# A change to a kernel

A Trainium2 kernel in Tile for eight cores. Each change is traced through the code before it is run; then its result is given, and at the end why.

## The inputs

From the reference program:

~~~python
kernel_name = 'mk_macaron_d1_jaxref_r8_432e40'
_drawn_inputs = setup_float32
def setup_float32(seed: int=0):
    np.random.seed(seed)
    _w = jnp.asarray
    def _L0_attn_setup():
        import jax, jax.numpy as jnp
        import numpy as np
        B, S = (2, 128)
        HIDDEN = 256
        NUM_K, NUM_V = (16, 32)
        DK, DV = (128, 128)
        KCONV = 4
        EPS = 1e-06
        KEY_DIM = NUM_K * DK
        VAL_DIM = NUM_V * DV
        RATIO = NUM_V // NUM_K
        def _l2norm(x):
            return x * jax.lax.rsqrt(jnp.sum(x * x, axis=-1, keepdims=True) + 1e-06)
        key = jax.random.key(0)
        ks = jax.random.split(key, 8)
        sc = lambda k, shape, s=0.02: jax.random.normal(k, shape, jnp.float32) * s
        return {'hidden_states': jax.random.normal(ks[0], (B, S, HIDDEN), jnp.float32), 'W_qkvz': sc(ks[1], (HIDDEN, 2 * KEY_DIM + 2 * VAL_DIM)), 'W_ba': sc(ks[2], (HIDDEN, 2 * NUM_V)), 'conv_weight': sc(ks[3], (2 * KEY_DIM + VAL_DIM, KCONV), 0.1), 'A_log': jnp.log(jax.random.uniform(ks[4], (NUM_V,), jnp.float32, 0.001, 16.0)), 'dt_bias': jnp.ones((NUM_V,), jnp.float32), 'norm_weight': jnp.ones((DV,), jnp.float32), 'W_out': sc(ks[5], (VAL_DIM, HIDDEN))}
    _L0_attn_in = _L0_attn_setup()
    def _L0_ffn_setup():
        import jax, jax.numpy as jnp
        import numpy as np
        E = 8
        TOP_K = 2
        D = 256
        M = 896
        B, S = (2, 256)
        key = jax.random.key(0)
        kx, kg, k1, k2, k3 = jax.random.split(key, 5)
        x = jax.random.normal(kx, (B, S, D), dtype=jnp.float32)
        gate_w = jax.random.normal(kg, (D, E), dtype=jnp.float32) / np.sqrt(D)
        w1 = jax.random.normal(k1, (E, D, M), dtype=jnp.float32) / np.sqrt(D)
        w2 = jax.random.normal(k2, (E, M, D), dtype=jnp.float32) / np.sqrt(M)
        w3 = jax.random.normal(k3, (E, D, M), dtype=jnp.float32) / np.sqrt(D)
        return {'x': x, 'gate_w': gate_w, 'w1': w1, 'w2': w2, 'w3': w3}
    _L0_ffn_in = _L0_ffn_setup()
    _d = {'L0_attn_hidden_states': _L0_attn_in['hidden_states'], 'L0_attn_W_qkvz': _L0_attn_in['W_qkvz'], 'L0_attn_W_ba': _L0_attn_in['W_ba'], 'L0_attn_conv_weight': _L0_attn_in['conv_weight'], 'L0_attn_A_log': _L0_attn_in['A_log'], 'L0_attn_dt_bias': _L0_attn_in['dt_bias'], 'L0_attn_norm_weight': _L0_attn_in['norm_weight'], 'L0_attn_W_out': _L0_attn_in['W_out'], 'L0_ffn_gate_w': _L0_ffn_in['gate_w'], 'L0_ffn_w1': _L0_ffn_in['w1'], 'L0_ffn_w2': _L0_ffn_in['w2'], 'L0_ffn_w3': _L0_ffn_in['w3']}
    _x0 = _d['L0_attn_hidden_states']
    _d['L0_attn_hidden_states'] = jax.random.normal(jax.random.fold_in(jax.random.key(0), 1), (8, 256, 256), dtype=_x0.dtype)
    del _x0
    return _d
def setup_float32(seed=0):
    import zlib
    import numpy as np
    out = dict(_drawn_inputs(seed))
    spreads = {'L0_attn_dt_bias': (1.0, 0.6), 'L0_attn_norm_weight': (1.0, 0.6)}
    factors = {'L0_attn_W_ba': 8.0, 'L0_attn_A_log': 4.494}
    for name, (base, spread) in spreads.items():
        noise = np.random.default_rng([zlib.crc32(name.encode()), seed]).standard_normal(out[name].shape)
        drawn = base * np.exp(spread * noise) if base else spread * noise
        out[name] = jnp.asarray(drawn.astype(out[name].dtype))
    for name, factor in factors.items():
        out[name] = (out[name] * factor).astype(out[name].dtype)
    return out
def setup_inputs():
    return {k: jnp.asarray(v).astype(jnp.bfloat16) for k, v in setup_float32(0).items()}
~~~

## The kernel

This version passes the check below. Parts that the changes do not touch are left out, as marked.

~~~python
import numpy as np
import ml_dtypes
import concourse.bass as bass
import concourse.tile as tile
from concourse import mybir
F = mybir.dt.float32
B = mybir.dt.bfloat16
U32 = mybir.dt.uint32
I32 = mybir.dt.int32
OP = mybir.AluOpType
AF = mybir.ActivationFunctionType
AX = mybir.AxisListType
CAP = 96
NE = 8
NRES = 2
NEG = -30000.0
def input_shard_spec():
    return {"L0_attn_hidden_states": (("core_a", "core_b", "hbm"), None, None)}
def _consts():
    p = np.arange(128)[:, None]
    f = np.arange(128)[None, :]
    ident = (p == f)
# ... lines 23 to 28 left out
    eye16 = np.tile(np.eye(16).reshape(1, 256), (128, 1))
    blob = np.concatenate([ident, tri_s, tri_i, ones, negm, m1, m2, eye16, -1.0 * (p >= 64), (p % 32) == f[:, :32]], axis=1)
    return blob.astype(ml_dtypes.bfloat16)
def kernel(tc: tile.TileContext, ins: dict, outs: list) -> None:
    nc = tc.nc
    PE, V, S, G, SY = nc.tensor, nc.vector, nc.scalar, nc.gpsimd, nc.sync
    hid = ins["L0_attn_hidden_states"]
    wq, wba, cwt = ins["L0_attn_W_qkvz"], ins["L0_attn_W_ba"], ins["L0_attn_conv_weight"]
    alog, dtb, nw, wo = ins["L0_attn_A_log"], ins["L0_attn_dt_bias"], ins["L0_attn_norm_weight"], ins["L0_attn_W_out"]
    gw, w1, w2, w3 = ins["L0_ffn_gate_w"], ins["L0_ffn_w1"], ins["L0_ffn_w2"], ins["L0_ffn_w3"]
    out = outs[0]
    ctab = nc.inline_tensor(_consts())
    itab = nc.inline_tensor(np.tile(np.concatenate([np.arange(CAP) - 512.0, np.arange(8)])[None, :], (128, 1)).astype(np.float32))
    with tc.sbuf_pool(name="const", bufs=1) as cp, tc.sbuf_pool(name="wts", bufs=1) as wp:
        x0b = cp.tile([128, 2, 256], B, name="x0b")
        SY.dma_start(out=x0b[:], in_=hid[0].rearrange("(b p) d -> p b d", p=128))
        cst = cp.tile([128, 1057], B, name="cst")
        SY.dma_start(out=cst[:], in_=ctab[:])
        gwt = cp.tile([128, 2, 8], B, name="gwt")
        SY.dma_start(out=gwt[:], in_=gw[:, :].rearrange("(k p) e -> p k e", p=128))
        iot = cp.tile([128, CAP + 8], F, name="iot")
        SY.dma_start(out=iot[:], in_=itab[:])
        ident, tri_s, tri_i, ones, negm = (cst[:, 128 * i:128 * i + 128] for i in range(5))
        lm1, lm2, eye16, ind = cst[:, 640:704], cst[:, 704:768], cst[:, 768:1024], cst[0:96, 1025:1057]
        iota = iot[:, 0:CAP]
        iota8 = iot[:, CAP:CAP + 8]
        cwr = cp.tile([64, 512], B, name="cwr")
        SY.dma_start(out=cwr[:], in_=cwt[:, :].rearrange("(b p) j -> b (p j)", p=128))
        def load_expert(pool, e, eng):
            a = pool.tile([128, 2, 896], B, name=f"w1_{e}")
            eng.dma_start(out=a[:], in_=w1[e].rearrange("(k p) m -> p k m", p=128))
            c = pool.tile([128, 2, 896], B, name=f"w3_{e}")
            eng.dma_start(out=c[:], in_=w3[e].rearrange("(k p) m -> p k m", p=128))
            b = pool.tile([128, 7, 256], B, name=f"w2_{e}")
            eng.dma_start(out=b[:], in_=w2[e].rearrange("(k p) d -> p k d", p=128))
            return a, b, c
        resident = [load_expert(wp, e, SY) for e in range(NRES)]
        wbat = cp.tile([128, 2, 64], B, name="wbat")
        alb = cp.tile([128, 32], B, name="alb")
        dtt = cp.tile([128, 32], B, name="dtt")
        nwb = cp.tile([128, 1], B, name="nwb")
        def load_small():
            SY.dma_start(out=wbat[:], in_=wba[:, :].rearrange("(k p) e -> p k e", p=128))
            SY.dma_start(out=alb[:], in_=alog[:].rearrange("(o n) -> o n", o=1).to_broadcast([128, 32]))
            SY.dma_start(out=dtt[:], in_=dtb[:].rearrange("(o n) -> o n", o=1).to_broadcast([128, 32]))
            SY.dma_start(out=nwb[:], in_=nw[:].rearrange("(p o) -> p o", o=1))
        xa = cp.tile([128, 2, 256], F, name="xa")
        xb = cp.tile([128, 2, 256], F, name="xb")
        xc = cp.tile([128, 2, 256], B, name="xc")
        def rsqrt(dst, src, tmp):
            V.tensor_scalar(dst.bitcast(I32), src.bitcast(I32), -0.5, 1597463007.0, OP.mult, OP.add)
            for _ in range(2):
                V.tensor_tensor(tmp, dst, dst, OP.mult)
                V.scalar_tensor_tensor(tmp, tmp, -0.5, src, OP.mult, OP.mult)
                V.scalar_tensor_tensor(dst, tmp, 1.5, dst, OP.add, OP.mult)
        def layernorm(x, pool, psp, tag, bufs=1, tpool=None):
            st = pool.tile([128, 2, 6], F, name="ln_st", tag="ln_st")
            mv = pool.tile([128, 2, 2], F, name="ln_mv", tag="ln_mv")
            rs = pool.tile([128, 2, 1], F, name="ln_rs", tag="ln_rs")
            xn = (tpool or pool).tile([128, 2, 256], F, name="ln_xn", tag="oz" if tpool else "ln_xn")
            hi = (tpool or pool).tile([128, 2, 256], B, name="ln_hi", tag="ozT" if tpool else "ln_hi")
            lo = (tpool or pool).tile([128, 2, 256], B, name="ln_lo", tag="ozT" if tpool else "ln_lo")
# ... lines 91 to 93 left out
            vv = pool.tile([128, 2, 1], F, name="ln_vv", tag="ln_vv")
            V.tensor_scalar(vv[:], mv[:, :, 1:2], 1e-5, None, OP.add)
            tm = pool.tile([128, 2, 1], F, name="ln_tm", tag="ln_tm")
            rsqrt(rs[:], vv[:], tm[:])
            for b in range(2):
                V.tensor_scalar(xn[:, b], x[:, b], mv[:, b, 0:1], rs[:, b], OP.subtract, OP.mult)
            V.tensor_copy(hi[:], xn[:])
            V.tensor_tensor(lo[:], xn[:], hi[:], OP.subtract)
            xT = pool.tile([128, 2, 2, 256], B, name="ln_xT", tag="ln_xT")
            for s, src in ((0, hi), (1, lo)):
                tp = psp.tile([128, 2, 256], B, name="ln_tp", tag=tag, bufs=bufs)
# ... lines 105 to 109 left out
                else:
                    S.activation(xT[:, s], tp[:], AF.Copy)
            return hi, xT
        def overflow(fp, hp, psp, x, hi, pos, wt, cni, wts):
            w1t, w2t, w3t = wts
            n = nc.values_load(cni[0:1, 0:1], engines=[mybir.EngineType.PE, mybir.EngineType.Activation, mybir.EngineType.Pool], min_val=0, max_val=256)
            with tc.If(n > CAP):
                for c0, e in ((c0, e) for c0 in range(CAP, 256, CAP) for e in range(NE)):
                    Po = fp.tile([128, 2, CAP], B, name="Po", tag="Po")
                    Pv = fp.tile([128, 2, CAP], B, name="Pv", tag="Pv")
                    for b in range(2):
                        G.tensor_scalar(Po[:, b], iota, float(c0), pos[:, b, e:e + 1], OP.add, OP.is_equal)
                        G.tensor_tensor(Pv[:, b], Po[:, b], wt[:, b, e:e + 1].to_broadcast([128, CAP]), OP.mult)
                    go = psp.tile([128, 2, CAP], F, name="go", tag="misc")
                    for k in range(2):
                        for b in range(2):
                            PE.matmul(go[:, k], lhsT=hi[:, b, 128 * k:128 * k + 128], rhs=Po[:, b], start=(b == 0), stop=(b == 1))
                    xo = fp.tile([128, 2, CAP], B, name="xo", tag="xo")
                    S.activation(xo[:], go[:], AF.Copy)
                    hT = hp.tile([128, 7, CAP], B, name="hT", tag="hT")
                    sg = hp.tile([128, 7, CAP], B, name="sg", tag="sg")
                    for m0, mn in ((0, 4), (4, 3)):
                        p1 = psp.tile([128, 4, CAP], F, name="p1", tag="h", bufs=4)
                        p3 = psp.tile([128, 4, CAP], F, name="p3", tag="h", bufs=4)
                        for pp, wt_ in ((p1, w1t), (p3, w3t)):
                            for m in range(mn):
                                for k in range(2):
                                    PE.matmul(pp[:, m], lhsT=wt_[e][:, k, 128 * (m0 + m):128 * (m0 + m) + 128], rhs=xo[:, k], start=(k == 0), stop=(k == 1))
                        S.activation(sg[:, m0:m0 + mn], p1[:, 0:mn], AF.Silu)
                        S.activation(hT[:, m0:m0 + mn], p3[:, 0:mn], AF.Copy)
                        G.tensor_tensor(hT[:, m0:m0 + mn], hT[:, m0:m0 + mn], sg[:, m0:m0 + mn], OP.mult)
                    to = psp.tile([CAP, 256], B, name="to", tag="misc")
                    for b in range(2):
                        PE.transpose(to[:, 128 * b:128 * b + 128], Pv[:, b], ident)
                    PvT = fp.tile([CAP, 256], B, name="PvT", tag="PvT")
                    S.activation(PvT[:], to[:], AF.Copy)
                    yo = psp.tile([CAP, 256], F, name="yo", tag="y", bufs=1)
                    for m in range(7):
                        PE.matmul(yo[:], lhsT=hT[:, m], rhs=w2t[e][:, m], start=(m == 0), stop=(m == 6))
                    yb = fp.tile([CAP, 256], B, name="yb", tag="yb")
                    S.activation(yb[:], yo[:], AF.Copy)
                    for b in range(2):
                        co = psp.tile([128, 256], F, name="co", tag=f"cb{b}")
                        PE.matmul(co[:], lhsT=PvT[:, 128 * b:128 * b + 128], rhs=yb[:], start=True, stop=True)
                        cs = fp.tile([128, 256], F, name="cs", tag="cs")
                        S.activation(cs[:], co[:], AF.Copy)
                        G.tensor_tensor(x[:, b], x[:, b], cs[:], OP.add)
        def moe(x, xout, extra):
            with tc.sbuf_pool(name="ffn", bufs=1, reuse_waits="tile") as fp, tc.sbuf_pool(name="ffh", bufs=2, reuse_waits="tile") as hp, \
                    tc.psum_pool(name="fps", bufs=1, reuse_waits="tile") as psp:
                wts = resident + extra
                w1t, w2t, w3t = ([w[i] for w in wts] for i in range(3))
                hi, xT = layernorm(x, fp, psp, "misc")
                lg_ps = psp.tile([128, 2, 8], F, name="lg_ps", tag="misc")
                for b in range(2):
                    for i, (s, k) in enumerate([(0, 0), (0, 1), (1, 0), (1, 1)]):
                        PE.matmul(lg_ps[:, b], lhsT=xT[:, s, k, 128 * b:128 * b + 128], rhs=gwt[:, k], start=(i == 0), stop=(i == 3))
                lg = fp.tile([128, 2, 8], F, name="lg")
                V.tensor_copy(lg[:], lg_ps[:])
                mx = fp.tile([128, 2, 8], F, name="mx")
                ix = fp.tile([128, 2, 8], U32, name="ix")
                for b in range(2):
                    V.max(mx[:, b], lg[:, b])
                    V.max_index(ix[:, b], mx[:, b], lg[:, b])
                ixf = fp.tile([128, 2, 2], F, name="ixf")
                V.tensor_copy(ixf[:], ix[:, :, 0:2])
                df = fp.tile([128, 2, 1], F, name="df")
                V.tensor_tensor(df[:], mx[:, :, 0:1], mx[:, :, 1:2], OP.subtract)
                th = fp.tile([128, 2, 1], F, name="th")
                S.activation(th[:], df[:], AF.Tanh, scale=0.5)
                wgt = fp.tile([128, 2, 2], F, name="wgt")
                V.tensor_scalar(wgt[:, :, 0:1], th[:], 0.25, 0.25, OP.mult, OP.add)
                V.tensor_scalar(wgt[:, :, 1:2], th[:], -0.25, 0.25, OP.mult, OP.add)
                m1 = fp.tile([128, 2, 8], F, name="m1")
                m2 = fp.tile([128, 2, 8], F, name="m2")
                msk = fp.tile([128, 2, 8], B, name="msk")
                i8 = iota8[:, None, :].to_broadcast([128, 2, 8])
                V.tensor_tensor(m1[:], i8, ixf[:, :, 0:1].to_broadcast([128, 2, 8]), OP.is_equal)
                V.tensor_tensor(m2[:], i8, ixf[:, :, 1:2].to_broadcast([128, 2, 8]), OP.is_equal)
                V.tensor_tensor(msk[:], m1[:], m2[:], OP.add)
                ps_pos = psp.tile([128, 3, 8], F, name="ps_pos", tag="misc")
                for b in range(2):
                    PE.matmul(ps_pos[:, 2], lhsT=ones, rhs=msk[:, b], start=(b == 0), stop=(b == 1))
                PE.matmul(ps_pos[:, 0], lhsT=tri_s, rhs=msk[:, 0], start=True, stop=True)
                PE.matmul(ps_pos[:, 1], lhsT=ones, rhs=msk[:, 0], start=True, stop=False)
                PE.matmul(ps_pos[:, 1], lhsT=tri_s, rhs=msk[:, 1], start=False, stop=True)
                pos = fp.tile([128, 2, 8], F, name="pos")
                V.scalar_tensor_tensor(pos[:], msk[:], -512.0, ps_pos[:, 0:2], OP.mult, OP.add)
                Pm = fp.tile([128, 2, 8, CAP], B, name="Pm")
                for b in range(2):
                    V.tensor_tensor(Pm[:, b], iota[:, None, :].to_broadcast([128, 8, CAP]),
                                    pos[:, b, :, None].to_broadcast([128, 8, CAP]), OP.is_equal)
                G.tensor_tensor(m1[:], m1[:], wgt[:, :, 0:1].to_broadcast([128, 2, 8]), OP.mult)
                G.tensor_tensor(m2[:], m2[:], wgt[:, :, 1:2].to_broadcast([128, 2, 8]), OP.mult)
                wt = fp.tile([128, 2, 8], B, name="wt")
                G.tensor_tensor(wt[:], m1[:], m2[:], OP.add)
                Pw = fp.tile([128, 2, 8, CAP], B, name="Pw")
                for b in range(2):
                    G.tensor_tensor(Pw[:, b], Pm[:, b], wt[:, b, :, None].to_broadcast([128, 8, CAP]), OP.mult)
                cnf = fp.tile([128, 1], F, name="cnf")
                V.tensor_reduce(cnf[:], ps_pos[:, 2], AX.X, OP.max)
                cni = fp.tile([128, 1], I32, name="cni")
                V.tensor_copy(cni[:], cnf[:])
                overflow(fp, hp, psp, x, hi, pos, wt, cni, (w1t, w2t, w3t))
                xg = fp.tile([128, 2, 8 * CAP], B, name="xg")
                HW = 4 * CAP
                for hcol in range(2):
                    for k in range(2):
                        gp = psp.tile([128, HW], F, name="gp", tag="h", bufs=4)
                        for b in range(2):
                            PE.matmul(gp[:], lhsT=hi[:, b, 128 * k:128 * k + 128],
                                      rhs=Pm[:, b, 4 * hcol:4 * hcol + 4].rearrange("p e c -> p (e c)"), start=(b == 0), stop=(b == 1))
                        if k == 0:
                            V.tensor_copy(xg[:, k, HW * hcol:HW * hcol + HW], gp[:])
                        else:
                            S.activation(xg[:, k, HW * hcol:HW * hcol + HW], gp[:], AF.Copy)
                PwT = fp.tile([CAP, 8, 256], B, name="PwT")
                ye = fp.tile([CAP, 8, 256], B, name="ye")
                for e in range(NE):
                    sl = slice(CAP * e, CAP * e + CAP)
                    hT = hp.tile([128, 7, CAP], B, name="hT", tag="hT")
                    sg = hp.tile([128, 7, CAP], B, name="sg", tag="sg")
                    for m0, mn in ((0, 4), (4, 3)):
                        p1 = psp.tile([128, 4, CAP], F, name="p1", tag="h", bufs=4)
                        p3 = psp.tile([128, 4, CAP], F, name="p3", tag="h", bufs=4)
                        for m in range(mn):
                            for k in range(2):
                                PE.matmul(p1[:, m], lhsT=w1t[e][:, k, 128 * (m0 + m):128 * (m0 + m) + 128], rhs=xg[:, k, sl], start=(k == 0), stop=(k == 1))
                        for m in range(mn):
                            for k in range(2):
                                PE.matmul(p3[:, m], lhsT=w3t[e][:, k, 128 * (m0 + m):128 * (m0 + m) + 128], rhs=xg[:, k, sl], start=(k == 0), stop=(k == 1))
                        S.activation(sg[:, m0:m0 + mn], p1[:, 0:mn], AF.Silu)
                        V.tensor_tensor(hT[:, m0:m0 + mn], p3[:, 0:mn], sg[:, m0:m0 + mn], OP.mult)
                    tpw = psp.tile([CAP, 256], B, name="tpw", tag="misc")
                    for b in range(2):
                        PE.transpose(tpw[:, 128 * b:128 * b + 128], Pw[:, b, e], ident)
                    V.tensor_copy(PwT[:, e], tpw[:])
                    yp = psp.tile([CAP, 256], F, name="yp", tag="y", bufs=1)
                    for m in range(7):
                        PE.matmul(yp[:], lhsT=hT[:, m], rhs=w2t[e][:, m], start=(m == 0), stop=(m == 6))
                    S.activation(ye[:, e], yp[:], AF.Copy)
                for b in range(2):
                    cb = psp.tile([128, 256], F, name="cb", tag=f"cb{b}")
                    for e in range(NE):
                        PE.matmul(cb[:], lhsT=PwT[:, e, 128 * b:128 * b + 128], rhs=ye[:, e], start=(e == 0), stop=(e == NE - 1))
                    V.tensor_tensor(xout[:, b], cb[:], x[:, b], OP.add)
        with tc.psum_pool(name="cps", bufs=1, reuse_waits="tile") as cps:
            cwp = cps.tile([128, 4, 64], B, name="cwp")
            for j in range(4):
                PE.transpose(cwp[:, j], cwr[:].rearrange("b (p j) -> b j p", j=4)[:, j], ident[0:64, 0:64])
            cw = cp.tile([128, 4, 64], F, name="cw")
            V.tensor_copy(cw[:], cwp[:])
        with tc.sbuf_pool(name="wx1", bufs=1, side="right") as wx:
            extra = [load_expert(wx, e, SY) for e in range(NRES, NE)]
            load_small()
            G.tensor_copy(xb[:], x0b[:])
            moe(xb, xa, extra)
        with tc.sbuf_pool(name="ap", bufs=1, reuse_waits="tile") as ap, tc.sbuf_pool(name="a2", bufs=2, reuse_waits="tile") as a2, \
                tc.psum_pool(name="aps", bufs=1, reuse_waits="tile") as psp, \
                tc.tile_pool(name="scr", bufs=2, space=bass.MemoryType.DRAM) as dpool, \
                tc.tile_pool(name="zscr", bufs=1, space=bass.MemoryType.DRAM) as zpool:
            upg = tc.sbuf_pool(name="up", bufs=1, side="right", reuse_waits="tile")
            up = upg.__enter__()
            hi, xT = layernorm(xa, ap, psp, "a", 2, a2)
            Dm = up.tile([128, 16, 2, 2, 128], B, name="Dm")
            nwf = ap.tile([128, 1], F, name="nwf")
            V.tensor_copy(nwf[:], nwb[:])
            n4 = negm[:, None, :].to_broadcast([128, 4, 128])
            def decay(h):
                dp = psp.tile([128, 4, 128], F, name="dp", tag=("c0", "c1", "o0", "o1")[h % 4], bufs=1)
                for u in range(4):
                    v, c = u // 2, u % 2
                    hd = ind[:, 2 * h + v:2 * h + v + 1].to_broadcast([96, 128])
                    if h % 3 == 0:
                        PE.matmul(dp[:, u], lhsT=ident, rhs=negm, start=True, stop=False)
# ... lines 285 to 289 left out
                dc = a2.tile([128, 4, 128], F, name="dc", tag="oz", bufs=2)
                V.tensor_scalar(dc[:], dp[:], 0.0, None, OP.min)
                S.activation(Dm[:, h].rearrange("p v c i -> p (v c) i"), dc[:], AF.Exp)
            NY = 4
            ybuf = [up.tile([128, 4, 260], B, name=f"ysb{i}") for i in range(NY)]
            for i in range(NY):
                G.memset(ybuf[i][:, :, 0:3], 0.0)
            WS = 16512
            def diag(t):
                return t[:].rearrange("w (b x) -> (w b) x", x=2064)[:, 0:2048].rearrange("l (r c) -> l r c", c=128)[:, :, 0:16]
            ztile = a2.tile([128, 16, 128], B, name="X", tag="X", bufs=2)
            G.memset(ztile[:], 0.0)
            zscr = []
            for i in range(2):
                zscr.append([zpool.tile([16, WS], B, name=f"zscr{i}{x}") for x in range(2)])
                for x in range(2):
                    SY.dma_start(out=zscr[i][x][:, 0:16384].rearrange("w (p i) -> p w i", i=128), in_=ztile[:])
            Gs = []
            for i in range(2):
                g1 = ap.tile([128, 8, 4, 2, 16], B, name=f"G1_{i}")
                g2 = ap.tile([128, 8, 2, 2, 32], B, name=f"G2_{i}")
                g3 = ap.tile([128, 8, 64], B, name=f"G3_{i}")
# ... lines 312 to 314 left out
            nm3 = ap.tile([128, 1], F, name="nm3")
            V.tensor_copy(nm3[:], cst[:, 1024:1025])
            def proj(h, which, eng):
                if which == 0:
                    Wh = up.tile([128, 2, 512], B, name="Wh", tag="Wh", bufs=3)
                    SY.dma_start(out=Wh[:], in_=wq[:, 768 * h:768 * h + 512].rearrange("(k p) m -> p k m", p=128))
                    proj.W[h] = Wh
                Wh = proj.W[h]
                y = ybuf[h % NY]
                yp = psp.tile([128, 2, 256], F, name="yp", tag="a", bufs=2)
# ... lines 325 to 331 left out
                else:
                    S.activation(dst, yp[:], AF.Copy)
            proj.W = {}
            ba = psp.tile([128, 2, 64], F, name="ba", tag="a", bufs=2)
# ... lines 336 to 338 left out
            z = ap.tile([128, 2, 2, 32], F, name="gz")
            ba4 = ba[:].rearrange("p c (h r) -> p c h r", r=4)
            for c in range(2):
                V.tensor_tensor(z[:, 0, c].rearrange("p (h r) -> p h r", r=2), ba4[:, c, :, 2:4],
                                dtt[:].rearrange("p (h r) -> p h r", r=2), OP.add)
                V.tensor_scalar(z[:, 1, c].rearrange("p (h r) -> p h r", r=2), ba4[:, c, :, 0:2], -1.0, None, OP.mult)
            az = ap.tile([128, 2, 2, 32], F, name="az")
            V.scalar_tensor_tensor(az[:], z[:], -1.0, z[:], OP.mult, OP.max)
            S.activation(az[:], az[:], AF.Exp, scale=-1.0)
            S.activation(az[:], az[:], AF.Ln, bias=1.0)
            sp = ap.tile([128, 2, 2, 32], F, name="sp")
            V.scalar_tensor_tensor(sp[:], z[:], 0.0, az[:], OP.max, OP.add)
            ea = ap.tile([128, 32], F, name="ea")
            S.activation(ea[:], alb[:], AF.Exp)
            gg = ap.tile([128, 2, 32], F, name="gg")
            V.tensor_tensor(gg[:], sp[:, 0], ea[:, None, :].to_broadcast([128, 2, 32]), OP.mult)
            V.tensor_scalar(gg[:], gg[:], -1.0, -88.0, OP.mult, OP.max)
            gs = ap.tile([128, 2, 2, 32], B, name="gs")
            V.tensor_copy(gs[:, 0], gg[:])
            V.tensor_tensor(gs[:, 1], gg[:], gs[:, 0], OP.subtract)
            gc = psp.tile([128, 2, 32], F, name="gc", tag="a", bufs=2)
            for s in range(2):
                PE.matmul(gc[:], lhsT=tri_i, rhs=gs[:, s], start=(s == 0), stop=(s == 1))
            GB = ap.tile([128, 2, 2, 32], F, name="GB")
            V.tensor_copy(GB[:, 0], gc[:])
            V.scalar_tensor_tensor(GB[:, 1], gc[:], -1.0, sp[:, 1], OP.mult, OP.subtract)
            GS = ap.tile([128, 2, 2, 3, 32], B, name="GS")
# ... lines 366 to 369 left out
            gt = psp.tile([96, 2, 2, 128], B, name="gt", tag="a", bufs=2)
# ... lines 371 to 373 left out
            GT = ap.tile([96, 2, 2, 128], B, name="GT")
            V.tensor_copy(GT[:], gt[:])
            eG = ap.tile([128, 32], F, name="eG")
            S.activation(eG[:], gc[:, 1], AF.Exp)
            nG = ap.tile([128, 32], F, name="nG")
# ... lines 379 to 382 left out
            def hip(f):
                with tc.high_priority():
                    f()
            class Pair:
                pass
            def pair_steps(p):
# ... lines 389 to 393 left out
                H = (2 * p, 2 * p + 1)
                st = []
                def pre():
                    o.dg = []
                    for q, h in enumerate(H):
                        dg = up.tile([128, 4, 4, 128], B, name="dg", tag="dg", bufs=4)
                        for i, bk in enumerate([h, 16 + h, 32 + 2 * h, 33 + 2 * h]):
                            G.affine_select(out=dg[:, i], in_=cw[:, :, bk:bk + 1].to_broadcast([128, 4, 128]), pattern=[[0, 4], [1, 128]],
                                            compare_op=OP.is_equal, fill=0.0, base=0, channel_multiplier=-1)
                        o.dg.append(dg)
                st.append((-T, pre))
# ... lines 405 to 408 left out
                def convqk():
                    o.kq = [a2.tile([128, 2, 2, 128], B, name=f"kq{c}", tag=f"kq{c}", bufs=(2, 6)[c]) for c in range(2)]
                    o.sq = up.tile([128, 2, 2, 2, 128], B, name="sq", tag="sq", bufs=1)
                    for q, h in enumerate(H):
                        y = ybuf[h % NY]
                        qp = psp.tile([128, 2, 256], F, name="qp", tag="a", bufs=2)
                        for i in range(2):
                            for t in range(4):
                                PE.matmul(qp[:, 1 - i], lhsT=o.dg[q][:, i, t], rhs=y[:, i, t:t + 256], start=(t == 0), stop=(t == 3))
                        for c in range(2):
                            S.activation(o.kq[c][:, q], qp[:].rearrange("p k (c t) -> p k c t", c=2)[:, :, c], AF.Silu)
                            V.tensor_tensor(o.sq[:, q, c], o.kq[c][:, q], o.kq[c][:, q], OP.mult)
                st.append((tA[1], convqk))
                def convv():
                    o.vt = a2.tile([128, 2, 2, 256], B, name="vt", tag="vt", bufs=6)
                    for q, h in enumerate(H):
                        y = ybuf[h % NY]
                        vp = psp.tile([128, 2, 2, 128], F, name="vp", tag=("o0", "o1")[q] if p < EARLY else "a", bufs=1 if p < EARLY else 2)
                        for c in range(2):
                            for v in range(2):
                                for t in range(4):
                                    PE.matmul(vp[:, c, v], lhsT=y[:, 2 + v, 128 * c + t:128 * c + t + 128], rhs=o.dg[q][:, 2 + v, t], start=(t == 0), stop=(t == 3))
                        S.activation(o.vt[:, q], vp[:].rearrange("p c v d -> p c (v d)"), AF.Silu)
                st.append((tA[2], convv))
                def zproj():
                    o.zs = a2.tile([128, 2, 2, 256], B, name="zs", tag="zs", bufs=3)
                    for q in range(2):
                        zp = psp.tile([128, 2, 256], F, name="zp", tag=f"o{p % 2}", bufs=1)
                        for c in range(2):
                            for k in range(2):
                                PE.matmul(zp[:, c], lhsT=xT[:, 0, k, 128 * c:128 * c + 128], rhs=o.Wz[:, q, k], start=(k == 0), stop=(k == 1))
                        S.activation(o.zs[:, q], zp[:], AF.Silu)
                st.append((nb + 6, zproj))
                def ldz():
                    o.Wz = a2.tile([128, 2, 2, 256], B, name="Wz", tag="Wz", bufs=2)
                    for q, h in enumerate(H):
                        G.dma_start(out=o.Wz[:, q], in_=wq[:, 768 * h + 512:768 * h + 768].rearrange("(k p) m -> p k m", p=128))
                st.append((nb - 10, ldz))
                def norms():
                    np_ = psp.tile([128, 2, 2, 2], F, name="np", tag="c0" if p < EARLY else "a", bufs=1 if p < EARLY else 2)
# ... lines 449 to 452 left out
                    o.ss = a2.tile([128, 2, 2, 2], F, name="ss", tag="ss", bufs=7)
                    V.tensor_scalar(o.ss[:], np_[:], 1e-6, None, OP.add)
                    o.sqe = a2.tile([128, 2, 2, 1], F, name="sqe", tag="sqe", bufs=7)
                    V.tensor_scalar(o.sqe[:], o.ss[:, :, :, 1:2], 128.0 * 1e-6, None, OP.mult)
                    o.ik2 = a2.tile([128, 2, 2, 1], F, name="ik2", tag="ik2")
                    V.reciprocal(o.ik2[:], o.ss[:, :, :, 0:1])
                    nk = a2.tile([128, 2, 2, 1], F, name="nk", tag="nk")
                    tm = a2.tile([128, 2, 2, 1], F, name="tm", tag="tm")
# ... lines 461 to 466 left out
                def kkqk():
                    o.U = a2.tile([128, 2, 4, 128], B, name="U", tag="U", bufs=6)
                    o.P = a2.tile([128, 2, 4, 128], B, name="P", tag="P", bufs=6)
                    o.kt = a2.tile([128, 2, 128], B, name="kt", tag="kt", bufs=6)
                    o.dl = a2.tile([128, 2, 2, 1], F, name="dl", tag="dl", bufs=6)
                    km = up.tile([128, 2, 2, 2, 128], B, name="km", tag="km", bufs=1)
                    for q, h in enumerate(H):
                        sp2 = psp.tile([128, 2, 2, 128], F, name="sp2", tag=("c0", "c1")[q] if p < EARLY else "a", bufs=1 if p < EARLY else 2)
                        for c in range(2):
                            PE.matmul(sp2[:, c].rearrange("p a b -> p (a b)"), lhsT=o.kq[c][:, q, 0], rhs=o.kq[c][:, q].rearrange("p a b -> p (a b)"), start=True, stop=True)
                        for c in range(2):
                            S.activation(km[:, q, c].rearrange("p a b -> p (a b)"), sp2[:, c].rearrange("p a b -> p (a b)"), AF.Copy, scale=o.ik2[:, q, c])
                        for v in range(2):
                            V.tensor_tensor(o.U[:, q, 2 * v:2 * v + 2], km[:, q, :, 0], Dm[:, h, v], OP.mult)
# ... lines 481 to 484 left out
                    kp = psp.tile([128, 2, 128], B, name="kp", tag="c0" if p < EARLY else "a", bufs=1 if p < EARLY else 2)
                    for q in range(2):
                        PE.transpose(kp[:, q], o.kq[0][:, q, 0], ident)
                    for q in range(2):
                        S.activation(o.kt[:, q], kp[:, q], AF.Copy, scale=o.ik2[:, q, 0])
                st.append((tA[5], kkqk))
                def dump():
                    if pq == 0:
                        og.scr = dpool.tile([16, WS], B, name="scr", tag="scr")
                    SY.dma_start(out=og.scr[8 * pq:8 * pq + 8, 0:16384].rearrange("w (p i) -> p w i", i=128),
                                 in_=o.U[:].rearrange("p q u i -> p (q u) i"))
                st.append((tA[5] + 0.2, lambda: hip(dump)))
                ntag = "a" if (p >= 5 and p % 2) else "n"
                w0 = 8 * pq
                def xz_views(c):
                    return (t[:, w0:w0 + 8].rearrange("p u (a x c) -> p u a x c", x=2, c=c) for t in (og.X, og.Z))
                def l1():
                    g1 = Gs[p % 2][0]
                    Xh, Zh = xz_views(16)
                    gp = psp.tile([128, 8, 4, 16], F, name="gp", tag=ntag, bufs=2)
                    for u in range(8):
                        PE.matmul(gp[:, u], lhsT=o.U[:, u // 4, u % 4], rhs=Xh[:, u, :, 0, :], start=True, stop=True)
                    V.tensor_tensor(g1[:, :, :, 0, :], gp[:], lm1.rearrange("p (a c) -> p a c", c=16)[:, None].to_broadcast([128, 8, 4, 16]), OP.mult)
                def l1b():
                    g1 = Gs[p % 2][0]
                    Xh, Zh = xz_views(16)
                    xp = psp.tile([128, 8, 3, 16], F, name="xp", tag=ntag, bufs=2)
                    for u in range(8):
                        PE.matmul(xp[:, u], lhsT=og.Z[:, w0 + u], rhs=g1[:, u, 0:3, 0, :], start=True, stop=True)
                    zp = psp.tile([128, 8, 4, 16], F, name="zpn", tag=ntag, bufs=2)
                    for u in range(8):
                        PE.matmul(zp[:, u], lhsT=g1[:, u].rearrange("p a x c -> p (a x c)"), rhs=Zh[:, u, :, 1, :], start=True, stop=True)
                    V.tensor_tensor(Xh[:, :, 0:3, 0, :], xp[:], Xh[:, :, 0:3, 0, :], OP.add)
                    V.tensor_tensor(Zh[:, :, :, 1, :], zp[:], Zh[:, :, :, 1, :], OP.add)
                def l2():
                    g2 = Gs[p % 2][1]
                    Xh, Zh = xz_views(32)
                    gp = psp.tile([128, 8, 2, 32], F, name="gp", tag=ntag, bufs=2)
                    for u in range(8):
                        PE.matmul(gp[:, u], lhsT=o.U[:, u // 4, u % 4], rhs=Xh[:, u, :, 0, :], start=True, stop=True)
                    V.tensor_tensor(g2[:, :, :, 0, :], gp[:], lm2.rearrange("p (a c) -> p a c", c=32)[:, None].to_broadcast([128, 8, 2, 32]), OP.mult)
                def l2b():
                    g2 = Gs[p % 2][1]
                    Xh, Zh = xz_views(32)
                    xp = psp.tile([128, 8, 32], F, name="xp", tag=ntag, bufs=2)
                    for u in range(8):
                        PE.matmul(xp[:, u], lhsT=og.Z[:, w0 + u], rhs=g2[:, u, 0, 0, :], start=True, stop=True)
                    zp = psp.tile([128, 8, 2, 32], F, name="zpn", tag=ntag, bufs=2)
                    for u in range(8):
                        PE.matmul(zp[:, u], lhsT=g2[:, u].rearrange("p a x c -> p (a x c)"), rhs=Zh[:, u, :, 1, :], start=True, stop=True)
                    V.tensor_tensor(Xh[:, :, 0, 0, :], xp[:], Xh[:, :, 0, 0, :], OP.add)
                    V.tensor_tensor(Zh[:, :, :, 1, :], zp[:], Zh[:, :, :, 1, :], OP.add)
                def l3():
                    g3 = Gs[p % 2][2]
                    gp = psp.tile([128, 8, 64], F, name="gp", tag=ntag, bufs=2)
                    for u in range(8):
                        PE.matmul(gp[:, u], lhsT=o.U[:, u // 4, u % 4], rhs=og.X[:, w0 + u, 0:64], start=True, stop=True)
                    S.activation(g3[:], gp[:], AF.Copy, scale=nm3[:])
                def l3b():
                    g3 = Gs[p % 2][2]
                    zp = psp.tile([128, 8, 64], F, name="zpn", tag=ntag, bufs=2)
                    for u in range(8):
                        PE.matmul(zp[0:64, u], lhsT=g3[:, u], rhs=og.Z[:, w0 + u, 64:128], start=True, stop=True)
                    S.activation(og.Z[0:64, w0:w0 + 8, 64:128], zp[0:64], AF.Copy)
                for i, f in enumerate((l1, l1b, l2, l2b, l3, l3b)):
                    st.append((nb + 1.2 * i, f))
                def c0():
                    o.Y = a2.tile([128, 2, 4, 128], B, name="Y", tag="Y", bufs=2)
                    o.wY = a2.tile([128, 4, 128], B, name="wY", tag="wY", bufs=2)
                    yp0 = psp.tile([128, 4, 128], F, name="yp0", tag=f"c{p % 2}", bufs=1)
                    for u in range(4):
                        PE.matmul(yp0[:, u], lhsT=og.Z[:, w0 + 2 * u], rhs=o.vt[:, u // 2, 0, 128 * (u % 2):128 * (u % 2) + 128], start=True, stop=True)
                    S.activation(o.Y[:, 0], yp0[:], AF.Copy)
                    for u in range(4):
                        V.tensor_scalar(o.wY[:, u], o.Y[:, 0, u], o.dl[:, u // 2, u % 2], None, OP.mult)
                st.append((nb + 7.5, c0))
                def c1():
                    o.St = a2.tile([128, 2, 256], B, name="St", tag="St", bufs=2)
                    s1p = psp.tile([128, 2, 256], F, name="s1p", tag=f"c{p % 2}", bufs=1)
                    for q in range(2):
                        PE.matmul(s1p[:, q], lhsT=o.kt[:, q], rhs=o.wY[:, 2 * q:2 * q + 2].rearrange("p v d -> p (v d)"), start=True, stop=True)
                    S.activation(o.St[:], s1p[:], AF.Copy)
                st.append((nb + 9.5, c1))
                def c2():
                    o.R1 = a2.tile([128, 4, 128], B, name="R1", tag="R1", bufs=2)
                    o.eS = a2.tile([128, 2, 2, 2, 128], B, name="eS", tag="qS", bufs=2)
                    for q, h in enumerate(H):
                        ks = psp.tile([128, 2, 2, 128], F, name="ks", tag=f"c{p % 2}", bufs=1)
                        for i in range(2):
                            PE.matmul(ks[:, i].rearrange("p v d -> p (v d)"), lhsT=o.kq[1][:, q, i], rhs=o.St[:, q], start=True, stop=True)
                        for v in range(2):
                            S.activation(o.eS[:, q, :, v], ks[:, :, v], AF.Copy, scale=eG[:, 2 * h + v:2 * h + v + 1])
                        V.tensor_tensor(o.R1[:, 2 * q:2 * q + 2], o.vt[:, q, 1].rearrange("p (v d) -> p v d", v=2), o.eS[:, q, 0], OP.subtract)
                st.append((nb + 11.5, c2))
                def c3():
                    yp1 = psp.tile([128, 4, 128], F, name="yp1", tag=f"c{p % 2}", bufs=1)
                    for u in range(4):
                        PE.matmul(yp1[:, u], lhsT=og.Z[:, w0 + 2 * u + 1], rhs=o.R1[:, u], start=True, stop=True)
                    S.activation(o.Y[:, 1], yp1[:], AF.Copy)
                st.append((nb + 13.5, c3))
                def c6():
                    o.wo = a2.tile([128, 4, 256], B, name="wot", tag="wot", bufs=2)
                    G.dma_start(out=o.wo[:], in_=wo[512 * p:512 * p + 512, :].rearrange("(h p) d -> p h d", p=128))
                st.append((nb - 8, c6))
                o.out = [Pair(), Pair()]
                def o1(c):
                    r = o.out[c]
                    r.sm = a2.tile([128, 2, 2], F, name="sm", tag="sm")
                    r.op = psp.tile([128, 4, 128], F, name="op", tag=f"o{p % 2}", bufs=1)
                    for u in range(4):
                        if c:
                            PE.matmul(r.op[:, u], lhsT=ident, rhs=o.eS[:, u // 2, 1, u % 2], start=True, stop=False)
                        PE.matmul(r.op[:, u], lhsT=o.P[:, u // 2, 2 * (u % 2) + c], rhs=o.Y[:, c, u], start=(c == 0), stop=True)
                    junk = a2.tile([128, 128], B, name="junk", tag="junk")
                    for u in range(4):
                        S.activation(junk[:], r.op[:, u], AF.Square, accum_out=r.sm[:, u // 2, u % 2:u % 2 + 1])
                def o2(c):
                    r = o.out[c]
                    sme = a2.tile([128, 2, 2], F, name="sme", tag="sme")
                    V.scalar_tensor_tensor(sme[:], r.sm[:], 1.0 / 128.0, o.sqe[:, :, c].to_broadcast([128, 2, 2]), OP.mult, OP.add)
                    rst = a2.tile([128, 2, 2], F, name="rst", tag="rst")
                    tm2 = a2.tile([128, 2, 2], F, name="tm2", tag="tm2")
                    rsqrt(rst[:], sme[:], tm2[:])
                    r.oz = a2.tile([128, 4, 128], B, name="oz", tag="oz", bufs=2)
                    for u in range(4):
                        V.scalar_tensor_tensor(r.oz[:, u], r.op[:, u], rst[:, u // 2, u % 2:u % 2 + 1], o.zs[:, u // 2, c, 128 * (u % 2):128 * (u % 2) + 128], OP.mult, OP.mult)
                def o3(c):
                    r = o.out[c]
                    tz = psp.tile([128, 4, 128], B, name="tz", tag=f"o{p % 2}", bufs=1)
                    for u in range(4):
                        PE.transpose(tz[:, u], r.oz[:, u], ident)
                    r.ozT = a2.tile([128, 4, 128], B, name="ozT", tag="ozT", bufs=2)
                    S.activation(r.ozT[:], tz[:], AF.Copy, scale=nwf[:])
                def o4(c):
                    r = o.out[c]
                    ac = psp.tile([128, 256], F, name="ac", tag=f"o{p % 2}", bufs=1)
                    for u in range(4):
                        PE.matmul(ac[:], lhsT=r.ozT[:, u], rhs=o.wo[:, u], start=(u == 0), stop=(u == 3))
                    V.tensor_tensor(xb[:, c], ac[:], (xa if p == 0 else xb)[:, c], OP.add)
# ... lines 624 to 627 left out
            def group_steps(g):
# ... lines 629 to 633 left out
                def ld():
                    og.Li = a2.tile([128, 256], B, name="Li", tag="Li", bufs=1)
                    SY.dma_start(out=og.Li[0:nl].rearrange("p (r c) -> p r c", c=16), in_=diag(og.scr)[0:nl])
                st.append((base - 7, ld))
                def init():
                    og.nL = a2.tile([128, 16, 16], B, name="nL", tag="nL", bufs=1)
                    og.XZ = a2.tile([128, 2, 16, 16], B, name="XZ", tag="XZ", bufs=1)
                    V.tensor_scalar(og.nL[0:nl].rearrange("p i j -> p j i"), og.Li[0:nl].rearrange("p (j i) -> p j i", i=16), -1.0, None, OP.mult)
                    V.tensor_copy(og.XZ[0:nl, 1].rearrange("p a b -> p (a b)"), eye16[0:nl])
                st.append((base, init))
                def blk8(t):
                    return bass.AP(t.tensor, t.offset, [t.ap[0], [136, 2], [16, 8], [1, 8]])
                def sub(i):
                    tm = a2.tile([128, 2, 8, 8], B, name="tms", tag="tms", bufs=2)
                    nl8, z8 = blk8(og.nL[0:nl]), blk8(og.XZ[0:nl, 1])
                    V.tensor_tensor(tm[0:nl, :, 0:i, 0:i], nl8[:, :, i:i + 1, 0:i].to_broadcast([nl, 2, i, i]), z8[:, :, 0:i, 0:i], OP.mult)
                    with nc.allow_low_precision("bf16 inverse entries"):
                        V.tensor_reduce(z8[:, :, 0:i, i], tm[0:nl, :, 0:i, 0:i], AX.X, OP.add)
                for i in range(1, 8):
                    st.append((base + 0.45 * i, lambda i=i: sub(i)))
                def sub2():
                    Zt = og.XZ[0:nl, 1]
                    tm = a2.tile([128, 8, 8, 8], B, name="tm8", tag="tm8", bufs=2)
                    V.tensor_tensor(tm[0:nl], og.nL[0:nl, 8:16, None, 0:8].to_broadcast([nl, 8, 8, 8]), Zt[:, None, 0:8, 0:8].to_broadcast([nl, 8, 8, 8]), OP.mult)
                    T8 = a2.tile([128, 8, 8], B, name="T8", tag="T8", bufs=1)
                    with nc.allow_low_precision("bf16 inverse entries"):
                        V.tensor_reduce(T8[0:nl].rearrange("p c k -> p k c"), tm[0:nl], AX.X, OP.add)
                    tm = a2.tile([128, 8, 8, 8], B, name="tm8", tag="tm8", bufs=2)
                    V.tensor_tensor(tm[0:nl], T8[0:nl, :, :, None].to_broadcast([nl, 8, 8, 8]), Zt[:, None, 8:16, 8:16].to_broadcast([nl, 8, 8, 8]), OP.mult)
                    with nc.allow_low_precision("bf16 inverse entries"):
                        V.tensor_reduce(Zt[:, 0:8, 8:16], tm[0:nl].rearrange("p c k i -> p c i k"), AX.X, OP.add)
                st.append((base + 4, sub2))
                def fin():
                    V.tensor_copy(og.XZ[0:nl, 0].rearrange("p j c -> p c j"), og.XZ[0:nl, 1])
                    for x in range(2):
                        SY.dma_start(out=diag(zscr[g % 2][x])[0:nl], in_=og.XZ[0:nl, x])
                    for x, nm in enumerate(("X", "Z")):
                        t = a2.tile([128, 16, 128], B, name=nm, tag=nm, bufs=2)
                        SY.dma_start(out=t[:, 0:nw_], in_=zscr[g % 2][x][0:nw_, 0:16384].rearrange("w (p i) -> p w i", i=128))
                        setattr(og, nm, t)
                st.append((max(base + 6, S0 + GROUPS[g - 2][-1] * TC + 14 if g >= 2 else 0), fin))
                def hi_(f):
                    def g_():
                        with tc.high_priority():
                            f()
                    return g_
                return [(t, hi_(f)) for t, f in st]
            T = 10.0
            TC = 10.0
            S0 = 40.0
            EARLY = 5
            BARS = (0,)
            RELOAD = 40
            GROUPS = ((0,), (1, 2), (3, 4), (5, 6), (7,))
# ... lines 688 to 705 left out
            for t, f in plan:
# ... lines 707 to 716 left out
                f()
        with tc.sbuf_pool(name="wx3", bufs=1, reuse_waits="tile") as wx:
            moe(xb, xc, extra + [load_expert(wx, NE - 1, S)])
        wxg.__exit__(None, None, None)
        with tc.sbuf_pool(name="gat", bufs=1) as gp:
            every = gp.tile([128, 8, 2, 256], B, name="every")
# ... lines 723 to 729 left out
~~~

## The check

Each version is built for the chip and then run in the instruction-level simulator with its race detector on. The run must end, and the outputs must be finite and agree with the reference within bounds. A version can fail by a data race, a semaphore race, a deadlock, NaN or inf, wrong values, a read of memory that it has not written, or a refusal by the build. The simulator fills memory that was never written with NaN and refuses most reads of bytes that still belong to an earlier tile. Tile gives a tile its slot at its first write; tiles of one tag take their slots in the order in which the code first writes them, while other ready work may be reordered; a deadlock over slots is found when the kernel is built.

## Change 1, to the kernel above

~~~diff
--- before.py
+++ after.py
@@ -110,16 +110,21 @@
                 else:
                     S.activation(xT[:, s], tp[:], AF.Copy)
             return hi, xT
-        def overflow(fp, hp, psp, x, hi, pos, wt, cni, wts):
-            w1t, w2t, w3t = wts
-            n = nc.values_load(cni[0:1, 0:1], engines=[mybir.EngineType.PE, mybir.EngineType.Activation, mybir.EngineType.Pool], min_val=0, max_val=256)
+        def overflow(fp, hp, psp, x, hi, pos, wt, cni, sa, sb, sc):
+            n = nc.values_load(cni[0:1, 0:1], min_val=0, max_val=256)
+            wa, wc = (t[:, 0:1792].rearrange("p (k m) -> p k m", k=2) for t in (sa, sc))
+            wb = sb[:, 0:1792].rearrange("p (k d) -> p k d", k=7)
             with tc.If(n > CAP):
-                for c0, e in ((c0, e) for c0 in range(CAP, 256, CAP) for e in range(NE)):
+                with tc.For_i(0, (255 // CAP) * NE) as i:
+                    e = i % NE
+                    SY.dma_start(out=wa, in_=w1[bass.ds(e, 1)].rearrange("o (k p) m -> p (o k) m", p=128))
+                    SY.dma_start(out=wc, in_=w3[bass.ds(e, 1)].rearrange("o (k p) m -> p (o k) m", p=128))
+                    SY.dma_start(out=wb, in_=w2[bass.ds(e, 1)].rearrange("o (k p) d -> p (o k) d", p=128))
+                    G.tensor_scalar(pos[:, :, bass.ds(e, 1)], pos[:, :, bass.ds(e, 1)], -float(CAP), None, OP.add)
                     Po = fp.tile([128, 2, CAP], B, name="Po", tag="Po")
                     Pv = fp.tile([128, 2, CAP], B, name="Pv", tag="Pv")
-                    for b in range(2):
-                        G.tensor_scalar(Po[:, b], iota, float(c0), pos[:, b, e:e + 1], OP.add, OP.is_equal)
-                        G.tensor_tensor(Pv[:, b], Po[:, b], wt[:, b, e:e + 1].to_broadcast([128, CAP]), OP.mult)
+                    G.tensor_tensor(Po[:], iota[:, None, :].to_broadcast([128, 2, CAP]), pos[:, :, bass.ds(e, 1)].to_broadcast([128, 2, CAP]), OP.is_equal)
+                    G.tensor_tensor(Pv[:], Po[:], wt[:, :, bass.ds(e, 1)].to_broadcast([128, 2, CAP]), OP.mult)
                     go = psp.tile([128, 2, CAP], F, name="go", tag="misc")
                     for k in range(2):
                         for b in range(2):
@@ -131,13 +136,12 @@
                     for m0, mn in ((0, 4), (4, 3)):
                         p1 = psp.tile([128, 4, CAP], F, name="p1", tag="h", bufs=4)
                         p3 = psp.tile([128, 4, CAP], F, name="p3", tag="h", bufs=4)
-                        for pp, wt_ in ((p1, w1t), (p3, w3t)):
+                        for pp, w_ in ((p1, wa), (p3, wc)):
                             for m in range(mn):
                                 for k in range(2):
-                                    PE.matmul(pp[:, m], lhsT=wt_[e][:, k, 128 * (m0 + m):128 * (m0 + m) + 128], rhs=xo[:, k], start=(k == 0), stop=(k == 1))
+                                    PE.matmul(pp[:, m], lhsT=w_[:, k, 128 * (m0 + m):128 * (m0 + m) + 128], rhs=xo[:, k], start=(k == 0), stop=(k == 1))
                         S.activation(sg[:, m0:m0 + mn], p1[:, 0:mn], AF.Silu)
-                        S.activation(hT[:, m0:m0 + mn], p3[:, 0:mn], AF.Copy)
-                        G.tensor_tensor(hT[:, m0:m0 + mn], hT[:, m0:m0 + mn], sg[:, m0:m0 + mn], OP.mult)
+                        V.tensor_tensor(hT[:, m0:m0 + mn], p3[:, 0:mn], sg[:, m0:m0 + mn], OP.mult)
                     to = psp.tile([CAP, 256], B, name="to", tag="misc")
                     for b in range(2):
                         PE.transpose(to[:, 128 * b:128 * b + 128], Pv[:, b], ident)
@@ -145,15 +149,13 @@
                     S.activation(PvT[:], to[:], AF.Copy)
                     yo = psp.tile([CAP, 256], F, name="yo", tag="y", bufs=1)
                     for m in range(7):
-                        PE.matmul(yo[:], lhsT=hT[:, m], rhs=w2t[e][:, m], start=(m == 0), stop=(m == 6))
+                        PE.matmul(yo[:], lhsT=hT[:, m], rhs=wb[:, m], start=(m == 0), stop=(m == 6))
                     yb = fp.tile([CAP, 256], B, name="yb", tag="yb")
                     S.activation(yb[:], yo[:], AF.Copy)
                     for b in range(2):
                         co = psp.tile([128, 256], F, name="co", tag=f"cb{b}")
                         PE.matmul(co[:], lhsT=PvT[:, 128 * b:128 * b + 128], rhs=yb[:], start=True, stop=True)
-                        cs = fp.tile([128, 256], F, name="cs", tag="cs")
-                        S.activation(cs[:], co[:], AF.Copy)
-                        G.tensor_tensor(x[:, b], x[:, b], cs[:], OP.add)
+                        V.tensor_tensor(x[:, b], x[:, b], co[:], OP.add)
         def moe(x, xout, extra):
             with tc.sbuf_pool(name="ffn", bufs=1, reuse_waits="tile") as fp, tc.sbuf_pool(name="ffh", bufs=2, reuse_waits="tile") as hp, \
                     tc.psum_pool(name="fps", bufs=1, reuse_waits="tile") as psp:
@@ -193,6 +195,8 @@
                 PE.matmul(ps_pos[:, 0], lhsT=tri_s, rhs=msk[:, 0], start=True, stop=True)
                 PE.matmul(ps_pos[:, 1], lhsT=ones, rhs=msk[:, 0], start=True, stop=False)
                 PE.matmul(ps_pos[:, 1], lhsT=tri_s, rhs=msk[:, 1], start=False, stop=True)
+                cni = fp.tile([128, 1], I32, name="cni")
+                V.tensor_reduce(cni[:], ps_pos[:, 2], AX.X, OP.max)
                 pos = fp.tile([128, 2, 8], F, name="pos")
                 V.scalar_tensor_tensor(pos[:], msk[:], -512.0, ps_pos[:, 0:2], OP.mult, OP.add)
                 Pm = fp.tile([128, 2, 8, CAP], B, name="Pm")
@@ -206,12 +210,12 @@
                 Pw = fp.tile([128, 2, 8, CAP], B, name="Pw")
                 for b in range(2):
                     G.tensor_tensor(Pw[:, b], Pm[:, b], wt[:, b, :, None].to_broadcast([128, 8, CAP]), OP.mult)
-                cnf = fp.tile([128, 1], F, name="cnf")
-                V.tensor_reduce(cnf[:], ps_pos[:, 2], AX.X, OP.max)
-                cni = fp.tile([128, 1], I32, name="cni")
-                V.tensor_copy(cni[:], cnf[:])
-                overflow(fp, hp, psp, x, hi, pos, wt, cni, (w1t, w2t, w3t))
-                xg = fp.tile([128, 2, 8 * CAP], B, name="xg")
+                xgf = fp.tile([128, 1792], B, name="xgf")
+                PwTf = fp.tile([128, 2048], B, name="PwTf")
+                yef = fp.tile([128, 2048], B, name="yef")
+                xg = xgf[:, 0:16 * CAP].rearrange("p (k s) -> p k s", k=2)
+                PwT, ye = (t[0:CAP].rearrange("p (e t) -> p e t", e=NE) for t in (PwTf, yef))
+                overflow(fp, hp, psp, x, hi, pos, wt, cni, xgf, PwTf, yef)
                 HW = 4 * CAP
                 for hcol in range(2):
                     for k in range(2):
@@ -223,8 +227,6 @@
                             V.tensor_copy(xg[:, k, HW * hcol:HW * hcol + HW], gp[:])
                         else:
                             S.activation(xg[:, k, HW * hcol:HW * hcol + HW], gp[:], AF.Copy)
-                PwT = fp.tile([CAP, 8, 256], B, name="PwT")
-                ye = fp.tile([CAP, 8, 256], B, name="ye")
                 for e in range(NE):
                     sl = slice(CAP * e, CAP * e + CAP)
                     hT = hp.tile([128, 7, CAP], B, name="hT", tag="hT")
~~~

### Trace

1. Hunks in order.
 - `overflow` header: takes three tiles `sa, sb, sc` instead of weight lists. `values_load` loses its engine list. Views `wa`, `wc` [128,2,896] and `wb` [128,7,256] are cut from the tiles.
 - Body head: 16 unrolled trips become `tc.For_i(0, (255 // CAP) * NE)`, with `e = i % NE`, three SY loads per trip, an in-place update of `pos`, and `Po`/`Pv` built in one instruction each.
 - Middle: matmuls read `wa`/`wc`, and `hT` is made by one V op from `p3` and `sg`.
 - Tail: `wb` feeds `yo`, V adds `co` to `x`, and tag `cs` goes.
 - `moe`: `cni` is reduced straight to I32 and earlier; `cnf` goes.
 - `moe`: `xgf`, `PwTf`, `yef` replace `xg`, `PwT`, `ye`, which become views. The later allocations of `PwT` and `ye` go.

2. Sizes and names. `wa` takes `xgf[:, 0:1792]`, and 2*896 = 1792 is the whole tile. `wb` takes 7*256 = 1792 of the 2048 in `PwTf`. `wc` takes 2*896 = 1792 of the 2048 in `yef`. The call passes `xgf, PwTf, yef` as `sa, sb, sc`, so `w1` lands in `xgf`, `w2` in `PwTf` and `w3` in `yef`, with no overlap. Space per partition: `xg` was 2*768*2 = 3072 B and is now 3584 B. `PwT` and `ye` stay at 4096 B, because a 96-partition tile reserves its bytes everywhere. `cs` returns 1024 B, so the total shrinks.

3. Loop count and expert index. 255 // 96 = 2, times 8 gives 16 trips. Trip 0 has e = 0, trip 7 has e = 7, trip 8 has e = 0, trip 15 has e = 7. The old generator ran c0 = 96 then 192, each over e = 0..7: the same 16 pairs in the same order.

4. Does the decrement of `pos` reproduce `iota + c0 == pos`? `iota` is -512..-417. For a chosen token of rank r, `pos` is r - 512. Trip 0 subtracts 96 from column 0 only, so `iota[j] == r - 608` means j = r - 96. Trip 8 subtracts again, giving j = r - 192. Trip 15 does this for column 7. A token with r < 96 goes below -512 and never matches. An unchosen token has `pos` in 0..255, at least -192 after both passes, never in -512..-417. All are exact integers in fp32. Equal to the old test.

5. Does anything read `pos` after it is changed? `Pm` is built on V before `overflow`; `Pw` reads `Pm` and `wt`. No printed line after the call reads `pos`. The second `moe` writes its own `pos`. Closed by `V.tensor_tensor(Pm[:, b], ... pos[:, b, :, None] ...)` standing before the call.

6. DRAM views. `w1[bass.ds(e, 1)]` is [1,256,896]; `o (k p) m -> p (o k) m` gives [128,2,896] with k step 128*896. The o step 229376 equals 2*114688, so the merge is regular. For `w2`, k step is 32768 and 7*32768 = 229376. Shapes match `wa`, `wc`, `wb`. On the SBUF side dim 0 is the partition and later steps stay in the row. The Trainium skill, on SBUF, takes partitions from dim 0 alone, and these destinations obey it. Last index: e = 7, inside the eight experts.

7. Registers. `n` used to be loaded on PE, Activation and Pool. The body now uses SY for loads and V for the `hT` multiply and the `x` add, and the loop's back edge joins every engine. Could an engine reach the branch without `n`? The engine list was removed, so the load is no longer confined to three engines. All engines read one word of `cni`, so they branch alike. `e` is needed on SY for DRAM offsets and on Pool for SBUF columns; both are inside the loop that owns `i`.

8. `cni` in I32. `V.tensor_reduce(cni[:], ps_pos[:, 2], AX.X, OP.max)` reads eight PSUM counts and writes a four-byte SBUF dtype. The guarded reductions in `sub` and `sub2` add into bf16; this one takes a max of integers up to 256 into a four-byte word. No partial sum is rounded. VectorE computes in fp32 and is exact below 2^24, so the cast is exact. A build refusal is conceivable but no printed line shows one. `ps_pos[:, 2]` is written by the two `ones` matmuls before, and its group closes with stop at b = 1.

9. Engine legality. G touches `pos`, `Po`, `Pv`, `iota`, `wt`: all SBUF. The old G multiply on `hT` and G add on `x` are replaced by V ops with one PSUM input each (`p3`, `co`), which meets the Trainium skill's PSUM rule of one PSUM tensor input per VectorE instruction. `Po` broadcast shapes are [128,2,96] on both inputs; `Pv` the same with `wt`.

10. PSUM slots. Tags are `misc` 1, `h` 4, `y` 1, `cb0` 1, `cb1` 1: eight banks, unchanged. In one trip `misc` holds `go`, then `to`; `go` ends at the `xo` copy, before the transposes need the bank. `h` takes p1, p3, p1, p3: four slots. `ps_pos` has its last readers, `pos` and `cni`, before the call, so `go` does not wait on anything behind it. No cycle appears. `p1` is [128,4,96] F = 1536 B, within one bank.

11. Loop-carried hazards. Trip 1's DMA into `wa` follows trip 0's matmul reads; the back edge is a drain plus two all-engine barriers. Within a trip Tile sets waits from DMA to matmul, from the `pos` write to the `Po` read, and from `co` to the V add. `x` is accumulated by V alone, trip by trip.

12. If the branch is not taken, are the shared tiles ever read unwritten? `xg` is written by four copies: k = 0,1 and columns 0:384, 384:768, covering all 1536 elements. `PwT[:, e]` and `ye[:, e]` are written for each e on partitions 0..95 before the `cb` matmuls. The leftover columns 1536:1792 and partitions 96..127 are read only by the loop, after its own DMAs. If the branch is taken, the copies overwrite `wa` after the loop, an ordering Tile sees on the same tile.

13. Slot timing is the delicate part. `xgf`, `PwTf`, `yef` are now first written inside the `If`, yet live past it. In the second `moe` the `ffn` pool can sit on bytes of `ap`/`a2`, with `reuse_waits="tile"`. Would a wait for an earlier tenant be skipped with the branch? The block is scheduled as one discrete unit and Tile sets the later V write's dependencies on the block and tile itself. Nothing printed shows the wait confined to the branch; it remains a residual risk and rests on the builder. All three have their own names and one slot, so no tag order is upset.

14. Removed parts. `cnf` and `cs` had no other readers. `w1t, w2t, w3t` are still used by the main expert loop. The late allocations of `PwT` and `ye` are replaced by views made before first use.

15. Weighing. The arithmetic, shapes, bank count and engine rules all close. The riskiest access is the conditional DMA into `xgf`, `PwTf` and `yef`, which the main path then reuses; it is closed on values by the full rewrite of `xg`, `PwT` and `ye`. Behind it stand the builder's handling of the `%` index and of the loop inside the branch. No step reached a certain fault, so the forecast is a pass.

Verdict before the run: it passes the check (chance of passing: 69 in 100).

### Result

The version was refused by the build.

~~~text
AssertionError: tensor_tensor on nc.gpsimd: is_equal with in0 dt.float32, in1 dt.float32 and out dt.bfloat16 has no Pool-engine datapath: with a floating-point out the Pool engine runs only pow, or add, subtract and mult on floating-point inputs (neuron-cc: NCC_IBIR766 "the Pool engine only supports pow/add/subtract/mult for float TensorTensor", or NCC_IXCG966 / NCC_IXCG083 when in0 is a 32- or 64-bit integer); use nc.vector.tensor_tensor
~~~

## Trying a fix

The message names `tensor_tensor` on `nc.gpsimd` with `is_equal`, two float32 inputs and a bfloat16 output. The change brings that in with `G.tensor_tensor(Po[:], iota[:, None, :]..., pos[:, :, bass.ds(e, 1)]..., OP.is_equal)`: `iota` and `pos` are F, `Po` is B. Before the change, `Po` came from `G.tensor_scalar`, a different instruction. For a floating-point output Pool's `tensor_tensor` offers only pow, or add, subtract and mult. The repair can supply the same comparison on an engine that has it in this form. `V` already forms `Pm` from `iota` and `pos` with these dtypes, so moving this one line there keeps the single broadcast compare and the running `pos`. The `Pv` product is a bfloat16 mult and the `pos` update is a `tensor_scalar` add; both may stay on `G`.

~~~diff
--- before.py
+++ after.py
@@ -124,5 +124,5 @@
                     Po = fp.tile([128, 2, CAP], B, name="Po", tag="Po")
                     Pv = fp.tile([128, 2, CAP], B, name="Pv", tag="Pv")
-                    G.tensor_tensor(Po[:], iota[:, None, :].to_broadcast([128, 2, CAP]), pos[:, :, bass.ds(e, 1)].to_broadcast([128, 2, CAP]), OP.is_equal)
+                    V.tensor_tensor(Po[:], iota[:, None, :].to_broadcast([128, 2, CAP]), pos[:, :, bass.ds(e, 1)].to_broadcast([128, 2, CAP]), OP.is_equal)
                     G.tensor_tensor(Pv[:], Po[:], wt[:, :, bass.ds(e, 1)].to_broadcast([128, 2, CAP]), OP.mult)
                     go = psp.tile([128, 2, CAP], F, name="go", tag="misc")
~~~

The compare now has the engine, operation and dtypes of the accepted `Pm` line, and no space or bank count moves. The new risk is that VectorE also needs the loop's index `e`; `values_load` has no engine list, so VectorE should follow the loop. Tile orders Pool's `pos` write, the compare and Pool's `Pv` read. The refusal may still hide a fault in the later loop lines or in the first writes of `xgf`, `PwTf` and `yef` inside the branch. Chance of passing: 77 in 100.

The patched version passed the check.

The patched version passed, so the one line moved to `V` lifts the refusal, and the run shows no further fault behind it. It was not run on a chip. The patch cures the fault for the check: the comparison is now one that the build accepts. The `pos` update and the `Pv` product stay on `G`. What it gives up is the compare's place on Pool; the single broadcast instruction and the loop remain.

## Why change 1 failed

The message gives the deciding rule: Pool's two-tensor instruction, with a floating-point output, has no comparison. The earlier code asked for the same comparison on Pool as `G.tensor_scalar(Po[:, b], iota, float(c0), pos[:, b, e:e + 1], OP.add, OP.is_equal)`, with `pos` as a per-partition scalar, and that form built. The change dropped the constant `c0`, merged the two `b` trips, and so turned the scalar into a second tensor.

On a chip. The build refuses this version, so no program exists and nothing reaches a chip.

The trace in hindsight. Step 9 went wrong. It wrote "G touches `pos`, `Po`, `Pv`, `iota`, `wt`: all SBUF" and checked memory and broadcast shapes, but not whether Pool has `OP.is_equal` in the two-tensor form.

The printed code gave a warning, though not the rule. The two-tensor comparisons printed in `moe`, for `m1`, `m2` and `Pm`, run on V, the last with the same input and output dtypes. The printed two-tensor work on G was mult or add. The printed Pool instructions with `is_equal` were of other forms, the removed `tensor_scalar` and `affine_select`.

Step 15 carried the error on when it wrote that the "engine rules all close". It named the conditional DMA into `xgf`, `PwTf` and `yef` as riskiest, with the `%` index and the loop inside the branch behind it. The patched version keeps all of these and passes, as it does the I32 reduction over which step 8 thought a refusal conceivable.

To carry over. When a Pool instruction changes form, here from `tensor_scalar` to `tensor_tensor`, check that its operation with those input and output dtypes exists on Pool in the new form; SBUF operands and matching shapes are not enough.
